# A change to a kernel

A Trainium2 kernel in raw Bass. Each change is traced through the code before it is run; then its result is given, and at the end why.

## The inputs

From the reference program:

~~~python
kernel_name = 'mk_vit_tower_postln_d2_tok_img512_r4_1fc5e0'
~~~

The reference program's inputs, by name, type and shape:

~~~text
x: float32 [32, 3, 96, 96]
L0_tok_W_main: float32 [64, 768]
L0_tok_b_main: float32 [64]
L0_tok_W_sx: float32 [16, 768]
L0_tok_b_sx: float32 [16]
L0_tok_W_sy: float32 [16, 768]
L0_tok_b_sy: float32 [16]
L0_tok_ln_g: float32 [128]
L0_tok_ln_b: float32 [128]
L0_attn_ke_w1: float32 [128, 128]
L0_attn_ke_b1: float32 [128]
L0_attn_ke_w2: float32 [128, 64]
L0_attn_ke_b2: float32 [64]
L0_attn_qe_w1: float32 [128, 128]
L0_attn_qe_b1: float32 [128]
L0_attn_qe_w2: float32 [128, 64]
L0_attn_qe_b2: float32 [64]
L0_attn_amp_w: float32 [128, 64]
L0_attn_amp_b: float32 [64]
L0_attn_v_w: float32 [128, 128]
L0_attn_v_b: float32 [128]
L0_attn_ln_g: float32 [128]
L0_attn_ln_b: float32 [128]
L0_attn_out_w: float32 [128, 128]
L0_attn_out_b: float32 [128]
L0_ffn_gamma: float32 [128]
L0_ffn_beta: float32 [128]
L0_ffn_Wd: float32 [64, 128, 128]
L0_ffn_spline_bases: float32 [64, 128, 16]
L0_ffn_spline_slopes: float32 [64, 128, 16]
L0_ffn_Wu: float32 [64, 128, 128]
L0_ffn_scale: float32 [64]
L1_attn_W_qkvb: float32 [1544, 128]
L1_attn_W_o: float32 [128, 512]
L1_attn_ln_g: float32 [128]
L1_attn_ln_b: float32 [128]
L1_ffn_gate_w: float32 [8, 128]
L1_ffn_w1: float32 [8, 512, 128]
L1_ffn_w2: float32 [8, 128, 512]
L1_ffn_w3: float32 [8, 512, 128]
L1_ffn_sw1: float32 [512, 128]
L1_ffn_sw2: float32 [128, 512]
~~~

## The kernel

This version passes the check below. Parts that the changes do not touch are left out, as marked.

~~~python
from contextlib import ExitStack
import concourse.bass as bass
from concourse import mybir
from concourse.alu_op_type import AluOpType as ALU
F32 = mybir.dt.float32
BF16 = mybir.dt.bfloat16
I32 = mybir.dt.int32
U8 = mybir.dt.uint8
ACT = mybir.ActivationFunctionType
X = mybir.AxisListType.X
D = 128
NIMG, NPATCH = 32, 36
# ... lines 13 to 15 left out
NT = 9
N = NT * 128
# ... lines 18 to 21 left out
E0, E1 = 64, 8
GRID = 16
NH, HD = 8, 64
TURNS = 3 * HD + 1
INNER = 512
NOV = NT - 1
GRP = 4
TILES4 = [(0, 4), (4, 8), (8, 11)]
FIRST_CHUNKS = [(0, 1), (1, 2), (2, 4), (4, 6)]
# ... lines 31 to 37 stand in the diff
    at, o = {}, 0
    for n, w in CONST:
        at[n] = (o, o + w)
        o += w
    return at, o
CAT, NCONST = places()
def vit_kernel(nc, A, out, stop=99, dbg=None):
    with ExitStack() as ctx:
        def sb(name, shape, dt=F32):
            return ctx.enter_context(nc.sbuf_tensor(name, shape, dt))
        cst = sb("cst", [128, NCONST])
        C = {n: cst[:, a:b] for n, (a, b) in CAT.items()}
        rows = sb("rows", [128, len(ROWS) * 128])
        R = {n: rows[:, i * 128:(i + 1) * 128] for i, n in enumerate(ROWS)}
        scale_row = sb("scale_row", [128, E0])
# ... lines 53 to 56 left out
        tab = regA[:, 0:4096]
        tab_hi = regA[:, 4096:6144].bitcast(BF16)
        tab_lo = regA[:, 6144:8192].bitcast(BF16)
        regW = sb("regW", [128, 2 * E0 * 128])
        wd, wu = regW[:, 0:E0 * 128], regW[:, E0 * 128:]
        W1 = E1 * INNER
        w1, w3, w2 = regW[:, 0:W1], regW[:, W1:2 * W1], regW[:, 2 * W1:3 * W1]
        gate = sb("gate", [128, E1])
# ... lines 65 to 73 left out
        B = [ball[:, i * NI:(i + 1) * NI] for i in range(4)]
# ... lines 75 to 81 left out
        table_seen = sb("table_seen", [128, 2])
        zb = sb("zb", [128, 512], BF16)
        oneb = sb("oneb", [128, 128], BF16)
        trib = sb("trib", [128, 128], BF16)
        sgT = sb("sgT", [128, N], BF16)
        tsum = sb("tsum", [128, E0])
        csum = sb("csum", [128, 8])
        tsig8 = sb("tsig8", [128, E0], BF16)
        csigb = sb("csigb", [128, E0], BF16)
        key = sb("key", [128, NT, E0])
        kmax = sb("kmax", [128, NT])
        wtop = sb("wtop", [128, NT])
        oh = sb("oh", [128, NT, 2, E0], BF16)
        rk = sb("rk", [128, NT, E0])
        small = sb("small", [128, 16])
        srow = sb("srow", [128, E0])
        pos = sb("pos", [128, NT])
        ohs = sb("ohs", [128, N], BF16)
        k64 = sb("k64", [128, 6, E0])
        offs = sb("offs", [128, E0 + NOV], I32)
# ... lines 102 to 111 stand in the diff
        xT = regW[:, 8192:8192 + N]
        halves = regW[:, 9344:10880].rearrange("p (n s x) -> p n s x", n=2, s=2)
        graw = [regW[:, a:a + 1560].rearrange("p (t h x) -> p t h x", h=NH, x=65) for a in (10880, 12440)]
# ... lines 115 to 118 left out
        homes = [attw[:, 0:512], tokw[:, 1024:1536], sgT[:, 0:1024].bitcast(F32), ohs[:, 0:1024].bitcast(F32),
# ... lines 120 to 143 left out
        ps = ctx.enter_context(nc.psum_tensor("ps", [128, 4096], F32))
        def bank(b, n=512, p=128):
            return ps[0:p, b * 512:b * 512 + n]
        S = {}
# ... lines 148 to 150 left out
        sems("in_const", "in_first", "in_rows", "in_tok0", "in_tok1", "in_tok2", "in_tok3", "in_patches1", "in_patches2", "in_wd", "in_wu", "in_att", "in_tab", "in_qkv", "in_heads", "in_ffn", "in_ffn2", "stored")
        sems("dve_step", "pool_step", "consts_made", "pads_zero", "var_ready", "rstd_ready")
        sems("tok_ps", "tok_own", "tok_used", "h0_ready", "job_ps", "job_act", "job_dve", "minus_abs", "z_exp", "ln_ready", "phase_held", "sines", "kq_ready",
# ... lines 154 to 160 stand in the diff
             "o_ps", "o_done", "o_recip", "o_scaled", "ot_ps", "ot_done", "y_ps", "y_done", "l1_step")
        sems("h3_ready", "h3T_ready", "gate_ps", "s1_ps", "s1_used", "sh_ps", "sh_early_ps", "sh_early_done", "sh_added", "up_ps", "silu_done", "g_done",
             "y1_ps", "y1_copied", "ov_up_ready", "ov_down_ready", "h3T_ps", "top_ready", "wtop_exp")
        block = ctx.enter_context(nc.Block())
        count = {}
        HG = E0 // 2 // GRP
        LG = NOV // GRP
        def window_starts(eng, a, n):
            return nc.values_load_multi_w_load_instructions(
                offs[0:1, a:a + n], engines=[eng.engine], min_val=0, max_val=N,
                skip_runtime_bounds_check_because="slots, from counts of the N tokens, or N for the padding")[1]
# ... lines 172 to 175 left out
        def post(ins, name):
            ins.then_inc(S[name], 1)
            count[name] = count.get(name, 0) + 1
        def done(eng, ins, name):
            post(ins, name)
            eng.wait_ge(S[name], count[name])
# ... lines 182 to 188 left out
        JOB = {(what, g): n for n, (what, g, _) in enumerate(JOBS)}
# ... lines 190 to 202 left out
        BLOCKS = [slice(32 * i, 32 * i + 32) for i in range(4)]
        GROUPS = [(0, 3), (3, 6), (6, 9)]
        GROUP = [g for g, (a, b) in enumerate(GROUPS) for _ in range(a, b)]
# ... lines 206 to 227 left out
        SHARED = [(i, *cg) for i, cg in enumerate([(c, g) for c in range(4) for g in range(2)] + [(c, 2) for c in range(4)])]
# ... lines 229 to 231 left out
            return 5 + n % 2 if n < 8 else (2, 6, 6, 7)[n - 8]
        def scaled_by_act(b):
            return sum(len(halves_) for t, halves_ in ACT_HALVES.items() if t <= b)
# ... lines 235 to 240 stand in the diff
        @block.sync
        def _(sp):
            def load(dst, src, name):
                sp.dma_start(dst, src).then_inc(S[name], 16)
# ... lines 245 to 256 left out
            load(scale_row[:], A["scale"].partition_broadcast(128), "in_const")
# ... lines 258 to 263 left out
            load(tab[0:E0, :], A["tab"], "in_tab")
            load(tab[E0:128, :], A["tab"], "in_tab")
            if stop > 3:
                for dst, n in ((sw1, "sw1"), (sw2, "sw2")):
                    load(dst, A[n], "in_ffn")
                sp.wait_ge(S["win_copied"], (HG + LG) * GRP)
                sp.wait_ge(S["upper_copied"], HG * GRP)
                sp.wait_ge(S["ov0_ready"], 1)
# ... lines 272 to 298 left out
        def _(pe):
# ... lines 300 to 444 left out
            wait_used(pe, JOB["z1T", 2])
            for t in range(NT):
                for i, w in enumerate((tsig8, csigb)):
                    last = nc.tensor.matmul(ps[:, t * E0:(t + 1) * E0], sgT[:, t * 128:(t + 1) * 128], w[:],
                                            start=(i == 0), stop=(i == 1))
            post(last, "key_ps")
            def position_rows(o):
                for j in range(NT):
                    last = nc.tensor.matmul(ps[:, o + j * 128:o + (j + 1) * 128], pos[:, j:j + 1].to_broadcast([128, 128]),
                                            I, start=True, stop=True)
                post(last, "rows_ps")
            def spare_products(n):
                for _ in range(n):
                    nc.tensor.matmul(ps[:, 3584:4096], oneb[:], zb[:], start=True, stop=True)
            def route_and_sort(E, r, dup, meanwhile=lambda: None):
                if r == 0:
                    spare_products(14)
                pe.wait_ge(S["oh_ready"], r + 1)
                split = min(NT, 512 // E)
                parts_of = [(a, b) for a, b in ((1, split), (split, NT)) if a < b]
                nc.tensor.matmul(ps[:, 0:E], trib[:], oh[:, 0, 0, 0:E], start=True, stop=True)
                for a, b in parts_of:
                    nc.tensor.matmul(ps[:, a * E:b * E], trib[:], oh[:, a:b, 0, 0:E], start=True, stop=False)
                for i in reversed(range(NT - 1)):
                    for a, b in parts_of:
                        a = max(a, i + 1)
                        if a < b:
                            nc.tensor.matmul(ps[:, a * E:b * E], oneb[:], oh[:, i, 0:1, 0:E].to_broadcast([128, b - a, E]),
                                             start=False, stop=(i == 0))
                M = dup * E
                for i in range(NT):
                    last = nc.tensor.matmul(ps[0:M, 1024:1025], oh[:, i, 0:dup, 0:E], oneb[:, 0:1],
# ... lines 477 to 479 left out
                cnt = small[0:E, 0:1]
                tri = C["triS"][0:E, 0:E]
                for d in range(dup):
                    nc.tensor.matmul(ps[d * E:d * E + E, 1536:1537], tri, cnt, start=True, stop=True)
                post(nc.tensor.matmul(ps[:, 2048:2048 + E], cnt.to_broadcast([E, 128]), tri, start=True, stop=True), "start_ps")
                meanwhile()
                for j in range(NT):
                    if j == 3:
                        pe.wait_ge(S["route_cols"], r + 1)
                        o = 512
                        late, late128, last_slot = small[0:E, 3:4], small[0:E, 4:5], small[0:E, 5:6]
                        nc.tensor.matmul(ps[0:NOV, o:o + E], late.to_broadcast([E, NOV]), C["triI"][0:E, 0:E], start=True, stop=True)
                        nc.tensor.matmul(ps[0:NOV, o + 64:o + 64 + E], late.to_broadcast([E, NOV]), tri, start=True, stop=True)
                        nc.tensor.matmul(ps[0:NOV, o + 128:o + 128 + E], last_slot.to_broadcast([E, NOV]), I[0:E, 0:E],
                                         start=True, stop=False)
                        post(nc.tensor.matmul(ps[0:NOV, o + 128:o + 128 + E], late128.to_broadcast([E, NOV]), tri,
                                              start=False, stop=True), "late_ps")
                    if j == 6:
                        pe.wait_ge(S["pair_cols"], r + 1)
                        for c in range(2):
                            last = nc.tensor.matmul(ps[0:1, 512 + c * 128:512 + c * 128 + NOV], small[0:NOV, 9 + c:10 + c],
                                                    I[0:NOV, 0:NOV], start=True, stop=True)
                        post(last, "pairs_ps")
                    if j == NT - 1 and r == 1:
                        pe.wait_ge(S["pairs_ready"], 2)
                        pe.wait_ge(S["s1_used"], 9)
                        position_rows(0)
                    n = r * NT + j
                    pe.wait_ge(S["perm_made"], n + 1)
                    if j == 0:
                        pe.wait_ge(S["parts_mid"], r + 1)
                    pieces = [(j, 0), (j, 1), (j, 2)]
                    if j < 2:
# ... lines 513 to 522 left out
            def unsort(r, i):
# ... lines 524 to 527 left out
                for s_ in range(NT):
                    if i == 0:
                        pe.wait_ge(S["unperm_made"], r * NT + s_ + 1)
                    last = nc.tensor.matmul(ps[:, o:o + 128], unperm[s_][:, i * 128:(i + 1) * 128], yrows[:, s_, :],
                                            start=(s_ == 0), stop=(s_ == NT - 1))
                post(last, "unsort_ps")
            def expert_windows(w, late, p):
                for g in range(2 * HG + LG):
                    late_group, up = g >= 2 * HG, g < 2 * HG and g % 2
                    a = g - HG if late_group else g // 2
                    first_window = g * GRP if late_group else up * E0 // 2 + a * GRP
                    at = window_starts(pe, first_window, GRP)
                    if a >= 2 or p > 0:
                        if up:
                            pe.wait_ge(S["upper_copied"], (p * HG + a - 1) * GRP)
                        else:
                            pe.wait_ge(S["win_copied"], (p * (HG + LG) + a - 1) * GRP)
                    if g == 2 * HG:
                        pe.wait_ge(S["ov0_ready"], p + 1)
                    for i in range(GRP):
                        e = first_window + i
                        wt = w[:, e * 128:(e + 1) * 128] if e < E0 else late[:, (e - E0) * 128:(e - E0 + 1) * 128]
# ... lines 550 to 593 stand in the diff
            if stop == 3:
                for i in range(4, NT):
                    unsort(0, i)
                return
# ... lines 598 to 611 left out
            def next_unit(*what):
                n = UNIT[what]
                assert n == count.get("unit_ps", 0)
# ... lines 615 to 843 left out
            pe.wait_ge(S["posrow_ready"], 2)
            def up(k):
# ... lines 846 to 849 left out
                if k >= E1:
                    pe.wait_ge(S["ov_up_ready"], k - E1 + 1)
# ... lines 852 to 857 left out
            def down(k):
# ... lines 859 to 861 left out
                if k >= E1:
                    pe.wait_ge(S["ov_down_ready"], k - E1 + 1)
# ... lines 864 to 874 left out
            pe.wait_ge(S["y1_copied"], E1 + NOV)
# ... lines 876 to 879 left out
            pe.wait_ge(S["accs_copied"], 2)
# ... lines 881 to 883 left out
        def _(act):
            act.wait_ge(S["pool_step"], 1)
            nc.scalar.activation(table_seen[:, 0:1], mhalf[:, 0:1], ACT.Gelu)
            act.wait_ge(S["in_first"], 32)
            def own_channels(g):
                a, b = TILES4[g]
                act.wait_ge(S["tok_ps"], 2 * g + 2)
                post(nc.scalar.activation(B[1][:, a * PI:b * PI], ps[:, 2 * g * 512:2 * g * 512 + (b - a) * PI], ACT.Identity,
                                          bias=Cc["tok_bias"]), "tok_own")
# ... lines 893 to 928 left out
            for g, (a, b) in enumerate(TILES4):
                for i in range(2):
                    act.wait_ge(S["phase_held"], 2 * g + i + 1)
                    v = B[3 + i][:, a * PI:b * PI]
                    post(nc.scalar.activation(v, v, ACT.Sin, bias=C["sin_bias"], scale=C["sin_scale"]), "sines")
            act.wait_ge(S["in_tab"], 32)
            nc.scalar.activation(tab_hi, tab, ACT.Copy).then_inc(S["tab_high"], 1)
            for g in range(3):
                columns("rnT", g, B[1], ACT.Identity, scale=Cc["ln_g"], bias=Cc["ln_b"])
            view = B[0][:, 0:N].rearrange("p (q b) -> p b q", b=NIMG)
            for g, (a, b) in enumerate(TILES4):
                o = wait_full(act, "h1T", g)
                n = min(3 * b, NIMG) - 3 * a
                post(nc.scalar.activation(view[:, 3 * a:3 * a + n, :],
                                          ps[:, o:o + n * NPATCH].rearrange("p (b q) -> p b q", q=NPATCH), ACT.Copy), "job_act")
            for g, (a, b) in enumerate(TILES9):
                o = wait_full(act, "h1B", g)
                post(nc.scalar.activation(HB[:, a:b, :], ps[:, o:o + (b - a) * 128].rearrange("p (t d) -> p t d", d=128), ACT.Copy),
# ... lines 947 to 949 left out
            for g, (a, b) in enumerate(TILES9):
                o = wait_full(act, "z1T", g)
                post(nc.scalar.activation(sgT[:, a * 128:b * 128], ps[:, o:o + (b - a) * 128], ACT.Sign,
                                          scale=Cc["gamma"], bias=Cc["beta"]), "job_act")
            def part_copies(r, src, between=lambda: None):
                act.wait_ge(S["z1_ready" if r == 0 else "h3_ready"], 3 if r == 0 else NT)
                flat = src[:, 0:NT, :].rearrange("p t d -> p (t d)")
                nc.scalar.activation(parts[0], flat, ACT.Copy).then_inc(S["parts_high"], 1)
                between()
                act.wait_ge(S["parts_rest"], r + 1)
                nc.scalar.activation(parts[1], rest, ACT.Copy).then_inc(S["parts_mid"], 1)
            part_copies(0, HA)
            for k in range(8):
                c = slice(512 * k, 512 * k + 512)
                act.wait_ge(S["tab_rest"], k + 1)
                nc.scalar.activation(tab_hi[E0:128, c], tab[E0:128, c], ACT.Copy)
                nc.scalar.activation(tab_lo[:, c], tab[:, c], ACT.Copy).then_inc(S["tab_low"], 1)
            def posrow(r, o):
# ... lines 968 to 984 stand in the diff
            act.wait_ge(S["perm_used"], NT)
            act.wait_ge(S["pairs_ready"], 1)
# ... lines 987 to 1005 stand in the diff
            post(nc.scalar.activation(HB[:, 0:NT, :], HB[:, 0:NT, :], ACT.Copy, scale=2.0), "twice_ready")
            act.wait_ge(S["in_heads"], 16)
            for c in (slice(0, 2), slice(HD, HD + 1)):
                nc.scalar.activation(w_heads[:, :, c], w_heads[:, :, c], ACT.Copy, scale=-1.0).then_inc(S["edges_ready"], 1)
            if stop == 3:
                return
            def relu_parts(g, h, side):
# ... lines 1013 to 1016 left out
                nc.scalar.activation(halves[:, k % 2, 0, :], unit_at(n, 0, 384), ACT.Relu).then_inc(S["relu_done"], 1)
                nc.scalar.activation(halves[:, k % 2, 1, :], unit_at(n, 0, 384), ACT.Relu, scale=-1.0).then_inc(S["relu_done"], 1)
            def copy_gram(g, h):
# ... lines 1020 to 1023 left out
                nc.scalar.activation(graw[g % 2][:, :, h, :], bank(G_BANK, 195).rearrange("p (t x) -> p t x", x=65),
                                     ACT.Copy).then_inc(S["gram_used"], 1)
            def copy_sums(g, half):
# ... lines 1027 to 1029 left out
                nc.scalar.activation(sumsT[:], unit_at(n, 0, 384), ACT.Copy).then_inc(S["sums_copied"], 1)
            def delta_of(b):
# ... lines 1032 to 1034 left out
                nc.scalar.activation(d[:, :, 64], hscs[:, b, 1, :], ACT.Copy)
                nc.scalar.activation(d[:, :, 0:64], by_head(bank(E_BANK[b])), ACT.Copy).then_inc(S["delta_done"], 1)
            def scale_outputs(b):
                upto(act, "ot_ps", b if b < 4 else b - 2)
                for h in ACT_HALVES[b]:
                    act.wait_ge(S["o_recip"], scaled_by_act(b - 1) + ACT_HALVES[b].index(h) + 1)
                    for i in range(4):
                        o = O_BANK[b][h] * 512 + i * 65
                        last = nc.scalar.activation(by_head(outs[PLACE[b]])[:, 4 * h + i, :], ps[:, o:o + 64], ACT.Copy,
                                                    scale=hscs[:, b, 5, 4 * h + i:4 * h + i + 1])
                    last.then_inc(S["o_scaled"], 1)
            def outputs_T(b):
                act.wait_ge(S["ot_ps"], b + 1)
                upto(act, "y_ps", b if b < 4 else b - 2)
                nc.scalar.activation(outT[PLACE[b]], bank(O_BANK[b][0]), ACT.Copy).then_inc(S["ot_done"], 1)
# ... lines 1050 to 1057 left out
            def shared_up(n):
                _, c, g = SHARED[n]
# ... lines 1060 to 1063 left out
            for g in range(3):
                for h in range(NH):
# ... lines 1066 to 1072 left out
                    if g == 0 and h == 2:
                        act.wait_ge(S["beta_ps"], 1)
                        nc.scalar.activation(beta[:], bank(XT_BANK[1], NT * NH).rearrange("p (t h) -> p t h", h=NH),
                                             ACT.Sigmoid).then_inc(S["beta_done"], 1)
# ... lines 1077 to 1115 left out
            def early_shared(n):
                a, b, o = ((0, 4, 3072), (4, 6, 3840))[n]
                act.wait_ge(S["sh_early_ps"], n + 1)
                post(nc.scalar.activation(sh_early[:, a * 128:b * 128], ps[:, o:o + (b - a) * 128], ACT.Copy), "sh_early_done")
            part_copies(1, HB, lambda: early_shared(0))
            early_shared(1)
            shared_up(8)
            shared_up(9)
            posrow(1, 0)
            act.wait_ge(S["perm_used"], 2 * NT)
            post(nc.scalar.activation(B[4][:, 0:N].rearrange("p (g n) -> p g n", g=3),
                                      ps[:, 1536:3072].rearrange("p (g n) -> p g n", g=3)[:, :, 0:384], ACT.Copy), "sorted_ready")
            shared_up(10)
            shared_up(11)
            starts, places = [], []
# ... lines 1131 to 1135 left out
            def result(k):
                if k % 4 == 0:
                    starts[:] = window_starts(act, k, 4)
# ... lines 1139 to 1141 left out
                post(nc.scalar.activation(B[5][:, bass.ds(starts[k % 4], 128)], ps[:, 2048 + (k % 2) * 512:2176 + (k % 2) * 512],
                                          ACT.Copy), "y1_copied")
            def late_down(k):
                if k == E1:
                    places[:] = late_weights(act, 0, NOV, (E1 - 1) * INNER)
                post(nc.scalar.activation(ov1[:, k % 2, 2, :], w2[:, bass.ds(places[k - E1], INNER)], ACT.Copy), "ov_down_ready")
            silu(0)
            for k in range(1, E1 + NOV):
                silu(k)
                result(k - 1)
                if E1 <= k + 1 < E1 + NOV:
                    late_down(k + 1)
            result(E1 + NOV - 1)
# ... lines 1155 to 1158 left out
        def _(pool):
            done(pool, nc.gpsimd.memset(mhalf[:], -0.5), "pool_step")
            nc.gpsimd.memset(zb[:], 0.0).then_inc(S["consts_made"], 1)
            nc.gpsimd.memset(oneb[:], 1.0).then_inc(S["consts_made"], 1)
            def inv_sqrt(p, a, b):
                n = count.get("rstd_ready", 0) + 1
# ... lines 1165 to 1172 left out
            nc.gpsimd.memset(B5u, 0.0).then_inc(S["upper_ready"], 1)
# ... lines 1174 to 1181 left out
            pool.wait_ge(S["pairs_ready"], 1)
            at = late_weights(pool, 0, NOV, (E0 - 1) * 128)
            for w, dst in ((wd, ov_wd), (wu, ov_wu)):
# ... lines 1185 to 1190 stand in the diff
            def unsort(n0):
                for i in range(NT):
                    tile_inv_sqrt(n0 + i + 1, i)
            pool.wait_ge(S["accs_copied"], 1)
            for s_, sign in ((0, 1.0), (1, -1.0)):
                nc.gpsimd.memset(featT[:, :, s_, :, 32], sign).then_inc(S["signs_set"], 1)
            unsort(0)
            for b, k in NORMS:
                if k == 0:
                    pool.wait_ge(S["y_ps"], b + 1)
                    nc.gpsimd.tensor_tensor(HA[:, b, :], HA[:, b, :], R["l1_b"], ALU.add).then_inc(S["hb_ready"], 1)
                tile_inv_sqrt(NORM[b, k], b)
            if stop > 4:
                pool.wait_ge(S["sh_early_done"], 2)
                pool.wait_ge(S["perm_used"], 2 * NT)
                post(nc.gpsimd.tensor_tensor(HB[:, 0:6, :], HB[:, 0:6, :], sh_early.rearrange("p (t d) -> p t d", d=128), ALU.add),
# ... lines 1207 to 1209 left out
        def _(dve):
            def step(ins):
                done(dve, ins, "dve_step")
            def norm_stats(src, p, a, b):
                for i in range(a, b):
                    last = nc.vector.bn_stats(stats[0:p, i, :], src[0:p, i, :])
# ... lines 1216 to 1219 left out
                post(nc.vector.tensor_scalar(rstd[0:p, a:b], mv[0:p, a:b, 1], EPS, None, ALU.add), "var_ready")
                return count["var_ready"]
            def norm_scaled(src, dst, p, a, b, n):
# ... lines 1223 to 1299 left out
            nc.vector.tensor_copy(trib[:], C["triS"]).then_inc(S["consts_made"], 1)
# ... lines 1301 to 1397 left out
            def part_low(r):
                dve.wait_ge(S["parts_mid"], r + 1)
                nc.vector.tensor_tensor(parts[2], rest, parts[1], ALU.subtract).then_inc(S["parts_low"], 1)
# ... lines 1401 to 1410 left out
            def perm_to(r, a, b):
                for j in range(a, b):
# ... lines 1413 to 1417 left out
                    post(nc.vector.tensor_scalar(perms[j % 4], C["slot"], pos[:, j:j + 1], None, ALU.is_equal), "perm_made")
                    if r == 0 and j < 8:
# ... lines 1420 to 1422 left out
                        nc.vector.tensor_tensor(tab[:, c], tab[:, c], tab_hi[:, c], ALU.subtract).then_inc(S["tab_rest"], 1)
            def route(E, r, dup, weight):
# ... lines 1425 to 1431 left out
                step(nc.vector.tensor_tensor(rk[:, :, 0:E], ps[:, 0:NT * E].rearrange("p (t e) -> p t e", e=E),
                                             srow[:, 0:E].unsqueeze(1).to_broadcast([128, NT, E]), ALU.add))
                step(nc.vector.tensor_tensor(rk[:, :, 0:E], rk[:, :, 0:E], oh[:, :, 0, 0:E], ALU.mult))
                step(nc.vector.tensor_reduce(pos[:], rk[:, :, 0:E], X, ALU.add))
# ... lines 1436 to 1439 left out
                step(nc.vector.tensor_scalar(k64[0:E, 0, 0:8], C["tile_end"][0:E, :], small[0:E, 0:1], None, ALU.is_lt, ALU.add,
                                             accum_out=small[0:E, 3:4]))
                step(nc.vector.tensor_scalar(small[0:E, 4:5], small[0:E, 3:4], 128.0, None, ALU.mult))
                done(dve, nc.vector.tensor_scalar(small[0:E, 5:6], small[0:E, 2:3], -128.0, None, ALU.add), "route_cols")
                perm_to(r, 3, 5)
                dve.wait_ge(S["late_ps"], r + 1)
                kc = C["kcol"][0:NOV, :]
                o = 512
                in_k = k64[0:NOV, 0, 0:E]
                step(nc.vector.tensor_scalar(in_k, ps[0:NOV, o:o + E], kc, None, ALU.is_le))
                step(nc.vector.scalar_tensor_tensor(in_k, ps[0:NOV, o + 64:o + 64 + E], kc, in_k, ALU.is_le, ALU.subtract))
                step(nc.vector.scalar_tensor_tensor(k64[0:NOV, 1, 0:E], ps[0:NOV, o + 128:o + 128 + E], C["k128"][0:NOV, :], in_k,
                                                    ALU.subtract, ALU.mult, accum_out=small[0:NOV, 11:12]))
                step(nc.vector.scalar_tensor_tensor(k64[0:NOV, 2, 0:E], C["expert1"][0:NOV, 0:E], 1.0, in_k, ALU.mult, ALU.mult,
                                                    accum_out=small[0:NOV, 12:13]))
                step(nc.vector.tensor_scalar(small[0:NOV, 8:9], small[0:NOV, 12:13], 0.0, float(N), ALU.is_equal, ALU.mult))
                step(nc.vector.tensor_tensor(small[0:NOV, 10:11], small[0:NOV, 11:12], small[0:NOV, 8:9], ALU.add))
                step(nc.vector.tensor_scalar(small[0:NOV, 8:9], small[0:NOV, 12:13], 1.0, 0.0, ALU.subtract, ALU.max))
                done(dve, nc.vector.tensor_scalar(small[0:NOV, 9:10], small[0:NOV, 8:9], float(weight), None, ALU.mult), "pair_cols")
                perm_to(r, 5, NT)
                dve.wait_ge(S["pairs_ps"], r + 1)
                nc.vector.tensor_copy(offs[0:1, 0:E], srow[0:1, 0:E])
                nc.vector.tensor_copy(offs[0:1, E:E + NOV], ps[0:1, 640:640 + NOV])
                done(dve, nc.vector.tensor_copy(ovx[0:1, :], ps[0:1, 512:512 + NOV]), "pairs_ready")
                if r == 0:
# ... lines 1465 to 1473 stand in the diff
            def tile_stats(buf, i):
                step(nc.vector.bn_stats(stats[:, i, :], buf[:, i, :]))
                step(nc.vector.bn_aggr(mv[:, i, :], stats[:, i, :]))
                post(nc.vector.tensor_scalar(rstd[:, i:i + 1], mv[:, i, 1:2], EPS, None, ALU.add), "tile_var")
            def tile_norm(buf, i, n):
                dve.wait_ge(S["tile_rstd"], n)
                return nc.vector.tensor_scalar(buf[:, i, :], buf[:, i, :], mv[:, i, 0:1], rstd[:, i:i + 1], ALU.subtract, ALU.mult)
            def unsort_and_norm(r, n0, name, between=lambda i: None):
                for i in range(NT):
                    dve.wait_ge(S["unsort_ps"], r * NT + i + 1)
                    o = (UNSORT_BANK[r] + i % 3) * 512
                    done(dve, nc.vector.scalar_tensor_tensor(HA[:, i, :], ps[:, o:o + 128], scl[:, i:i + 1], HB[:, i, :],
                                                             ALU.mult, ALU.add), "unsort_used")
                    tile_stats(HA, i)
                    if i:
                        post(tile_norm(HA, i - 1, n0 + i), name)
# ... lines 1490 to 1541 stand in the diff
                dve.wait_ge(S["relu_done"], 2 * k + low + 1)
                if r >= 6 and not low:
                    dve.wait_ge(S["gram_ps"], r - 5)
                    if side == 0:
                        dve.wait_ge(S["unit_ps"], UNIT["sum", (r - 6) // 8, (r - 6) % 8 // 4] + 1)
                ins = nc.vector.scalar_tensor_tensor(featT[:, r % 6, low, :, 0 if side else 33:32 if side else 65],
                                                     unit_at(n, 1, 384).rearrange("p (c t) -> p c t", t=32), 0.0,
                                                     halves[:, k % 2, low, :].rearrange("p (c t) -> p c t", t=32),
                                                     ALU.min if low else ALU.max, ALU.mult)
                if low:
                    post(ins, "unit_used")
# ... lines 1553 to 1559 left out
            def own(ins):
                own_steps[0] += 1
                ins.then_inc(S["l1_step"], 1)
                dve.wait_ge(S["l1_step"], own_steps[0])
            def query_sums(g, half):
# ... lines 1565 to 1567 left out
                post(nc.vector.tensor_scalar(hscs[:, a:b, 3, 4 * half:4 * half + 4],
                                             unit_at(n, 1, 384).rearrange("p (t i x) -> p t i x", t=3, i=4)[:, :, :, 0], 8.0 * EPS, None,
                                             ALU.mult), "unit_used")
# ... lines 1571 to 1594 left out
            def causal_scores(g):
                if g >= 2:
                    dve.wait_ge(S["o_ps"], 2 * GROUPS[g - 2][1])
                nc.vector.tensor_tensor(causal[g % 2].rearrange("p (t h) x -> p t h x", t=3), graw[g % 2][:, :, :, 33:65],
                                        C["maskT"].unsqueeze(1).unsqueeze(1).to_broadcast([128, 3, NH, 32]),
                                        ALU.mult).then_inc(S["scores_ready"], 1)
# ... lines 1601 to 1615 left out
            def outputs(b):
                hsc = hscs[:, b]
                for h in range(2):
# ... lines 1619 to 1628 left out
                    nc.vector.tensor_tensor(by_head(outs[PLACE[b]])[:, hs_, :], o[:, :, 0:64],
                                            hsc[:, 5, hs_].unsqueeze(2).to_broadcast([128, 4, 64]), ALU.mult).then_inc(S["o_done"], 1)
# ... lines 1631 to 1729 left out
            step(nc.vector.tensor_tensor(lg, lg, C["prefer"].unsqueeze(1).to_broadcast([128, NT, E1]), ALU.mult))
# ... lines 1731 to 1735 left out
            places = late_weights(dve, 0, NOV, (E1 - 1) * INNER)
# ... lines 1737 to 1755 left out
def pack(a):
# ... lines 1757 to 1789 left out
    o["cols"] = np.stack([cols[n] for n in COLS], axis=1)
    o["scale"] = a["L0_ffn_scale"]
    o["attw"] = np.concatenate([a["L0_attn_ke_w1"], a["L0_attn_qe_w1"], two(a["L0_attn_ke_w2"]), two(a["L0_attn_qe_w2"]),
# ... lines 1793 to 1795 left out
    tab = np.stack([a["L0_ffn_spline_bases"], a["L0_ffn_spline_slopes"]], axis=0)
    o["tab"] = tab.transpose(1, 3, 0, 2).reshape(E0, -1)
    w = a["L1_attn_W_qkvb"].reshape(NH, 3 * HD + 1, 128)
    q = np.arange(HD)
    turns = np.concatenate([np.roll(q, 2), np.roll(q, 1), q[-1:], q])
    o["qkw"] = np.concatenate([w[:, i * HD + turns].reshape(NH * TURNS, 128) for i in range(2)], axis=0).T
    o["vbw"] = np.concatenate([w[:, 2 * HD:3 * HD].reshape(NH * HD, 128), w[:, 3 * HD]], axis=0).T
# ... lines 1803 to 1806 left out
    o["w2"] = a["L1_ffn_w2"].reshape(E1, 128, 4, 128).transpose(3, 0, 2, 1).reshape(128, -1)
# ... lines 1808 to 1810 left out
    i, j = np.arange(128)[:, None], np.arange(128)[None, :]
# ... lines 1812 to 1817 left out
    c["slot"] = np.broadcast_to(np.arange(N), (128, N))
    c["tile_end"] = np.broadcast_to(np.arange(1, 9) * 128, (128, 8))
    c["expert1"] = np.broadcast_to(np.arange(1, E0 + 1), (128, E0))
    c["invnorm"] = 1.0 / np.sqrt((np.arange(128) % NPATCH + 1) * 64.0)[:, None]
# ... lines 1822 to 1828 stand in the diff
    e = np.arange(E0)
    c["keybias"] = np.broadcast_to(-4096.0 * (e // 8) - e % 8, (128, E0))
    c["prefer"] = np.broadcast_to(8.0 - np.arange(E1), (128, E1))
    o["consts"] = np.concatenate([np.asarray(c[n], f) for n, _ in CONST], axis=1)
    return {k: np.ascontiguousarray(v, f) for k, v in o.items()}
def kernel(**inputs):
    import numpy as np
    from concourse import bacc
    from concourse.bass_utils import run_bass_kernel_spmd
    packed = pack({k: np.asarray(v) for k, v in inputs.items()})
# ... lines 1839 to 1843 left out
    return np.ascontiguousarray(got.reshape(4, NIMG, NT, D).transpose(1, 2, 0, 3).reshape(NIMG, NPATCH, D))
~~~

## The check

Each version is built for the chip and then run in the instruction-level simulator with its race detector on. The run must end, and the outputs must be finite and agree with the reference within bounds. A version can fail by a data race, a semaphore race, a deadlock, NaN or inf, wrong values, a read of memory that it has not written, or a refusal by the build. The simulator fills memory that was never written with NaN and refuses most reads of bytes that still belong to an earlier tile.

## Change 1, to the kernel above

~~~diff
--- before.py
+++ after.py
@@ -31,7 +31,7 @@
 TILES9 = [(0, 4), (4, 8), (8, 9)]
 CONST = [("ident", 128), ("maskimg", PI), ("maskU", 32), ("maskT", 32), ("triS", 128), ("triI", 128),
          ("slot", N), ("tile_end", 8), ("expert1", E0), ("invnorm", 1), ("sin_scale", 1), ("sin_bias", 1), ("kcol", 1), ("k128", 1),
-         ("slotcol", NT), ("keybias", E0), ("prefer", E1), ("one", 1), ("from_cell", GRID)]
+         ("slotcol", NT), ("keybias", E0), ("prefer", E1), ("one", 1), ("cell_end", GRID), ("fifteen", 1)]
 ROWS = ["tok_g", "tok_b", "v_b", "out_b", "l1_g", "l1_b"]
 COLS = ["tok_bias", "ke_b1", "qe_b1", "ke_b2", "qe_b2", "amp_b", "ln_g", "ln_b", "gamma", "beta"]
 def places():
@@ -102,10 +102,11 @@
         ovx = sb("ovx", [128, NOV], I32)
         hb = sb("hb", [128, 2, 128])
         scl = sb("scl", [128, NT])
-        masks = sb("masks", [128, 2, N], U8)
         upper = sb("upper", [128, N], U8)
         B5u = regA[:, 8192:8192 + N + 128]
         picked = regA[:, 0:2 * N].rearrange("p (v n) -> p v n", v=2)
+        below = [B[i][:, 0:N].bitcast(I32) for i in range(2)]
+        late_slots = sgT[0:E0, :]
         def by_head(t):
             return t.rearrange("p (h e) -> p h e", h=NH)
         featT = regA[:, 0:6 * 2 * 12 * 65].rearrange("p (r s c x) -> p r s c x", r=6, s=2, x=65)
@@ -154,7 +155,7 @@
              "retr_ready", "h1_ready", "z1_ready", "tab_rest", "y_final", "sig_ready", "key_ps")
         sems("parts_high", "parts_rest", "parts_mid", "parts_low", "oh_ready", "rank_ps", "cnt_ready", "start_ps", "route_cols", "rows_ps", "pair_cols", "late_ps", "slots_ready", "pairs_ps", "pairs_ready",
              "perm_made", "perm_used", "unperm_made", "unsort_ps", "unsort_used", "tile_var", "tile_rstd", "hb_ready", "twice_ready", "sorted_ready", "win_ps", "upper_ps", "win_copied", "upper_copied", "upper_ready", "merged", "u_ready", "cell_ready", "first_cells", "ov0_ready", "yT_ps",
-             "accs_copied", "hn_ready", "posrow_ready")
+             "accs_copied", "hn_ready", "posrow_ready", "late_slots", "late_row_ps", "upper_made", "frac_ready")
         sems("tab_split", "tab_high", "tab_low", "tab_ps", "tab_used", "mask_ready", "hs_ready", "h2_ready")
         sems("edges_ready", "unit_ps", "unit_used", "relu_done", "signs_set", "gram_ps", "gram_used", "sums_copied", "sums_ps", "beta_ps", "beta_done",
              "xT_ps", "xT_done", "scores_ready", "solved", "e_ps", "delta_done",
@@ -235,6 +236,8 @@
         def upto(eng, name, n):
             if n > 0:
                 eng.wait_ge(S[name], n)
+        def cell_place(n):
+            return (n + 2) % 4 * 1024
         def unit_at(n, i, w=512):
             o = UNIT_BANKS[n % 2][i] * 512
             return ps[:, o:o + w]
@@ -550,44 +553,57 @@
                         o = (2 * up + a % 2) * 512 + i * 128
                         last = nc.tensor.matmul(ps[:, o:o + 128], wt, B[4][:, bass.ds(at[i], 128)], start=True, stop=True)
                     post(last, "upper_ps" if up else "win_ps")
-                    if p == 1 and g == 5:
-                        position_rows(2048)
+                    if p == 0 and g == 7:
+                        pe.wait_ge(S["late_slots"], 1)
+                        pe.wait_ge(S["posrow_ready"], 1)
+                        for c0, c1 in ((0, 512), (512, 1024), (1024, N)):
+                            last = nc.tensor.matmul(ps[:, 2048 + c0:2048 + c1], oneb[0:E0, :], late_slots[:, c0:c1], start=True, stop=True)
+                        post(last, "late_row_ps")
             def columns_to_rows(r):
                 for t in range(NT):
                     last = nc.tensor.transpose(ps[:, 1536 + t * 128:1536 + (t + 1) * 128], B[5][:, t * 128:(t + 1) * 128], I)
                 post(last, "yT_ps")
             route_and_sort(E0, 0, 2, lambda: spare_products(17))
+            position_rows(4096 - N)
             pe.wait_ge(S["in_wd"], 16)
             pe.wait_ge(S["sorted_ready"], 1)
             pe.wait_ge(S["pads_zero"], 1)
             expert_windows(wd, ov_wd, 0)
             pe.wait_ge(S["tab_split"], 1)
             pe.wait_ge(S["slots_ready"], 1)
-            pe.wait_ge(S["hn_ready"], 1)
+            pe.wait_ge(S["upper_made"], 1)
             n = 0
-            for g in range(GRID):
+            for g in reversed(range(GRID)):
                 for c in range(3):
+                    if n == 2:
+                        pe.wait_ge(S["win_copied"], (HG + LG) * GRP)
+                        pe.wait_ge(S["upper_copied"], HG * GRP)
                     if 4 <= n < 7:
                         pe.wait_ge(S["first_cells"], n - 3)
                     if n >= 7:
                         pe.wait_ge(S["tab_used"], n - 6)
                     cols_ = slice(c * 384, (c + 1) * 384)
                     for v in range(2):
-                        o = (n % 4) * 1024 + v * 512
+                        o = cell_place(n) + v * 512
                         w = (g * 2 + v) * 128
                         nc.tensor.matmul(ps[:, o:o + 384], tab_hi[:, w:w + 128], ohs[:, cols_], start=True, stop=False)
                     for v in range(2):
-                        o = (n % 4) * 1024 + v * 512
+                        o = cell_place(n) + v * 512
                         w = (g * 2 + v) * 128
                         half = slice(v * E0, (v + 1) * E0)
                         last = nc.tensor.matmul(ps[:, o:o + 384], tab_lo[half, w:w + 128], ohs[half, cols_], start=False, stop=True)
                     post(last, "tab_ps")
                     n += 1
+            pe.wait_ge(S["tab_used"], 3 * GRID - 6)
+            for _ in range(24):
+                nc.tensor.matmul(ps[:, 2048:2560], oneb[:], zb[:], start=True, stop=True)
             pe.wait_ge(S["hs_ready"], 1)
             pe.wait_ge(S["in_wu"], 16)
             expert_windows(wu, ov_wu, 1)
-            pe.wait_ge(S["win_copied"], 2 * (HG + LG) * GRP)
+            spare_products(10)
+            pe.wait_ge(S["merged"], 2)
             columns_to_rows(0)
+            spare_products(5)
             pe.wait_ge(S["accs_copied"], 1)
             for i in range(4):
                 unsort(0, i)
@@ -968,17 +984,17 @@
                 act.wait_ge(S["rows_ps"], r + 1)
                 post(nc.scalar.activation(B[3][:, 0:N], ps[:, o:o + N], ACT.Copy), "posrow_ready")
             def copy_windows(p):
+                firsts = [g * GRP for g in range(HG)] + [E0 + g * GRP for g in range(LG)]
+                at = window_starts(act, firsts[0], GRP)
                 for g in range(HG + LG):
-                    if g == HG and p == 1:
-                        posrow(0, 2048)
-                    if g == HG:
-                        act.wait_ge(S["merged"], p + 1)
-                    at = window_starts(act, g * GRP if g < HG else E0 + (g - HG) * GRP, GRP)
                     act.wait_ge(S["win_ps"], p * (HG + LG) + g + 1)
                     for i in range(GRP):
                         o = (g % 2) * 512 + i * 128
-                        ins = nc.scalar.activation(B[5][:, bass.ds(at[i], 128)], ps[:, o:o + 128], ACT.Copy)
-                        done(act, ins, "win_copied")
+                        post(nc.scalar.activation(B[5][:, bass.ds(at[i], 128)], ps[:, o:o + 128], ACT.Copy), "win_copied")
+                        if i == 0 and g + 1 < HG + LG:
+                            following = window_starts(act, firsts[g + 1], GRP)
+                        act.wait_ge(S["win_copied"], count["win_copied"])
+                    at = following
             def rows_out(r):
                 act.wait_ge(S["yT_ps"], r + 1)
                 post(nc.scalar.activation(B[4][:, 0:N], ps[:, 1536:1536 + N], ACT.Copy), "accs_copied")
@@ -987,19 +1003,27 @@
             post(nc.scalar.activation(B[4][:, 0:N].rearrange("p (g n) -> p g n", g=3),
                                       ps[:, 1536:3072].rearrange("p (g n) -> p g n", g=3)[:, :, 0:384], ACT.Identity,
                                       scale=Cc["gamma"], bias=Cc["beta"]), "sorted_ready")
+            posrow(0, 4096 - N)
             copy_windows(0)
-            done(act, nc.scalar.activation(B[5][:, 0:N], B[5][:, 0:N], ACT.Sigmoid), "hn_ready")
-            post(nc.scalar.activation(B[2][:, 0:N], B[5][:, 0:N], ACT.Copy, scale=float(GRID)), "u_ready")
+            nc.scalar.activation(table_seen[:, 0:1], C["one"], ACT.Sigmoid)
             for c in range(3):
                 act.wait_ge(S["tab_ps"], c + 1)
-                o = c * 1024
+                o = cell_place(c)
                 post(nc.scalar.activation(picked[:, :, c * 384:(c + 1) * 384],
                                           ps[:, o:o + 1024].rearrange("p (v n) -> p v n", v=2)[:, :, 0:384], ACT.Copy), "first_cells")
-            act.wait_ge(S["cell_ready"], 1)
-            for g in range(1, GRID):
-                if g >= 3:
-                    act.wait_ge(S["tab_used"], 3 * (g - 2))
-                post(nc.scalar.activation(masks[:, g % 2, :], B[1][:, 0:N], ACT.Relu, bias=C["from_cell"][:, g:g + 1]), "mask_ready")
+            act.wait_ge(S["merged"], 1)
+            done(act, nc.scalar.activation(B[5][:, 0:N], B[5][:, 0:N], ACT.Sigmoid), "hn_ready")
+            up_to_15 = B[2][:, 0:N].bitcast(I32)
+            for k in range(1, GRID):
+                if k >= 3:
+                    act.wait_ge(S["tab_used"], 3 * (k - 2))
+                g = GRID - 1 - k
+                post(nc.scalar.activation(below[k % 2], B[5][:, 0:N], ACT.Relu, scale=-float(GRID * 2 ** 24),
+                                          bias=C["cell_end"][:, g:g + 1]), "mask_ready")
+                if k == 1:
+                    done(act, nc.scalar.activation(up_to_15, B[5][:, 0:N], ACT.Relu, scale=-float(GRID), bias=C["fifteen"]), "cell_ready")
+                if k == 2:
+                    post(nc.scalar.activation(B[2][:, 0:N], up_to_15, ACT.Copy, scale=-1.0 / GRID, bias=15.0 / GRID), "u_ready")
             act.wait_ge(S["hs_ready"], 1)
             copy_windows(1)
             rows_out(0)
@@ -1185,6 +1209,11 @@
                 for i in range(NOV):
                     last = nc.gpsimd.tensor_copy(dst[:, i * 128:(i + 1) * 128], w[:, bass.ds(at[i], 128)])
                 post(last, "ov0_ready")
+            h, near, frac = B[5][:, 0:N], B[2][:, 0:N], B[4][:, 0:N]
+            pool.wait_ge(S["u_ready"], 1)
+            done(pool, nc.gpsimd.tensor_tensor(frac, h, near, ALU.subtract), "pool_step")
+            done(pool, nc.gpsimd.tensor_scalar(near, frac, 0.0, 1.0 / GRID, ALU.is_lt, ALU.mult), "pool_step")
+            post(nc.gpsimd.tensor_tensor(frac, frac, near, ALU.add), "frac_ready")
             def tile_inv_sqrt(n, i):
                 pool.wait_ge(S["tile_var"], n)
                 post(nc.gpsimd.tensor_tensor(rstd[:, i:i + 1], rstd[:, i:i + 1], mhalf[:, 0:1], ALU.pow), "tile_rstd")
@@ -1465,9 +1494,12 @@
                     step(nc.vector.tensor_scalar(ohs[0:M, :], C["slot"][0:M, :], small[0:M, 1:2], None, ALU.is_ge))
                     done(dve, nc.vector.scalar_tensor_tensor(ohs[0:M, :], C["slot"][0:M, :], small[0:M, 2:3], ohs[0:M, :],
                                                              ALU.is_lt, ALU.mult), "slots_ready")
-            def make_unperm(r):
+                    step(nc.vector.tensor_scalar(small[0:E, 13:14], small[0:E, 1:2], 128.0, None, ALU.add))
+                    post(nc.vector.scalar_tensor_tensor(late_slots, C["slot"][0:E, :], small[0:E, 13:14], ohs[0:E, :],
+                                                        ALU.is_ge, ALU.mult), "late_slots")
+            def make_unperm(r, a=0, b=NT):
                 dve.wait_ge(S["posrow_ready"], r + 1)
-                for s_ in range(NT):
+                for s_ in range(a, b):
                     if s_ == NT - 1:
                         dve.wait_ge(S["yT_ps"], r + 1)
                     post(nc.vector.tensor_scalar(unperm[s_], B[3][:, 0:N], C["slotcol"][:, s_:s_ + 1], None, ALU.is_equal), "unperm_made")
@@ -1490,52 +1522,60 @@
                     between(i)
                 post(tile_norm(HA, NT - 1, n0 + NT), name)
             route(E0, 0, 2, 128)
+            def split_table(k):
+                c = slice(512 * k, 512 * k + 512)
+                dve.wait_ge(S["tab_low"], k + 1)
+                ins = nc.vector.tensor_tensor(tab_lo[:, c], tab[:, c], tab_lo[:, c], ALU.subtract)
+                if k == 7:
+                    post(ins, "tab_split")
             def copy_upper(p):
+                at = window_starts(dve, E0 // 2, GRP)
                 for g in range(HG):
-                    at = window_starts(dve, E0 // 2 + g * GRP, GRP)
                     dve.wait_ge(S["upper_ps"], p * HG + g + 1)
                     for i in range(GRP):
                         o = (2 + g % 2) * 512 + i * 128
-                        done(dve, nc.vector.tensor_copy(B5u[:, bass.ds(at[i], 128)], ps[:, o:o + 128]), "upper_copied")
-                    if p == 0:
-                        c = slice(512 * g, 512 * g + 512)
-                        dve.wait_ge(S["tab_low"], g + 1)
-                        last = nc.vector.tensor_tensor(tab_lo[:, c], tab[:, c], tab_lo[:, c], ALU.subtract)
-                        if g == HG - 1:
-                            post(last, "tab_split")
-                dve.wait_ge(S["win_copied"], (p * (HG + LG) + HG) * GRP)
+                        post(nc.vector.tensor_copy(B5u[:, bass.ds(at[i], 128)], ps[:, o:o + 128]), "upper_copied")
+                        if i == 0 and g + 1 < HG:
+                            following = window_starts(dve, E0 // 2 + (g + 1) * GRP, GRP)
+                        dve.wait_ge(S["upper_copied"], count["upper_copied"])
+                    at = following
+                    if p == 0 and g < 5:
+                        split_table(3 + g)
+                    if p == 0 and g == 5:
+                        dve.wait_ge(S["late_row_ps"], 1)
+                        post(nc.vector.scalar_tensor_tensor(upper[:], C["slot"], srow[:, E0 // 2:E0 // 2 + 1], ps[:, 2048:2048 + N],
+                                                            ALU.is_ge, ALU.is_gt), "upper_made")
+                dve.wait_ge(S["win_copied"], (p + 1) * (HG + LG) * GRP)
+                if p == 0:
+                    dve.wait_ge(S["upper_made"], 1)
                 post(nc.vector.copy_predicated(B[5][:, 0:N], upper[:], B5u[:, 0:N]), "merged")
-            step(nc.vector.tensor_scalar(upper[:], C["slot"], srow[:, E0 // 2:E0 // 2 + 1], None, ALU.is_ge))
+            for k in range(3):
+                split_table(k)
             dve.wait_ge(S["upper_ready"], 1)
             copy_upper(0)
-            dve.wait_ge(S["hn_ready"], 1)
-            u, lp, cell, fl = B[2][:, 0:N], B[4][:, 0:N], B[0][:, 0:N].bitcast(I32), B[1][:, 0:N]
-            step(nc.vector.tensor_scalar(cell, B[5][:, 0:N], float(GRID), None, ALU.mult))
-            step(nc.vector.tensor_copy(lp, cell))
-            dve.wait_ge(S["u_ready"], 1)
-            step(nc.vector.tensor_tensor(fl, lp, u, ALU.is_gt))
-            done(dve, nc.vector.tensor_tensor(fl, lp, fl, ALU.subtract), "cell_ready")
-            step(nc.vector.scalar_tensor_tensor(lp, fl, float(GRID - 1), u, ALU.min, ALU.subtract))
+            frac = B[4][:, 0:N]
             dve.wait_ge(S["first_cells"], 3)
             n = 0
-            for g in range(1, GRID):
-                m = masks[:, g % 2, :]
-                dve.wait_ge(S["mask_ready"], g)
+            for k in range(1, GRID):
+                dve.wait_ge(S["mask_ready"], k)
                 for c in range(3):
                     dve.wait_ge(S["tab_ps"], n + 4)
                     if n >= 3:
                         dve.wait_ge(S["tab_used"], n - 2)
-                    o = ((n + 3) % 4) * 1024
+                    o = cell_place(n + 3)
                     src = ps[:, o:o + 1024].rearrange("p (v n) -> p v n", v=2)[:, :, 0:384]
                     dst = picked[:, :, c * 384:(c + 1) * 384]
-                    post(nc.vector.copy_predicated(dst, m[:, c * 384:(c + 1) * 384].unsqueeze(1).to_broadcast([128, 2, 384]), src), "tab_used")
+                    m = below[k % 2][:, c * 384:(c + 1) * 384]
+                    post(nc.vector.copy_predicated(dst, m.unsqueeze(1).to_broadcast([128, 2, 384]), src), "tab_used")
                     n += 1
             dve.wait_ge(S["tab_used"], n)
-            step(nc.vector.tensor_tensor(lp, lp, picked[:, 1, :], ALU.mult))
-            done(dve, nc.vector.tensor_tensor(lp, picked[:, 0, :], lp, ALU.subtract), "hs_ready")
+            dve.wait_ge(S["frac_ready"], 1)
+            step(nc.vector.scalar_tensor_tensor(frac, picked[:, 1, :], float(GRID), frac, ALU.mult, ALU.mult))
+            done(dve, nc.vector.tensor_tensor(frac, picked[:, 0, :], frac, ALU.add), "hs_ready")
+            dve.wait_ge(S["ov0_ready"], 2)
+            make_unperm(0, 0, 5)
             copy_upper(1)
-            dve.wait_ge(S["ov0_ready"], 2)
-            make_unperm(0)
+            make_unperm(0, 5, NT)
             def product(g, h, side, low):
                 n, r = UNIT[SIDE[side], g, h], g * NH + h
                 k = 2 * r + side
@@ -1822,7 +1862,8 @@
     c["sin_scale"] = np.where(i < 64, -PI32, PI32)
     c["sin_bias"] = np.where(i < 64, PI32 / 2, 0.0)
     c["kcol"] = i
-    c["from_cell"] = np.broadcast_to(1.0 - np.arange(GRID), (128, GRID))
+    c["cell_end"] = np.broadcast_to((np.arange(GRID) + 1.0) * 2 ** 24, (128, GRID))
+    c["fifteen"] = i * 0 + 15
     c["k128"] = i * 128
     c["one"] = i * 0 + 1
     c["slotcol"] = np.arange(NT)[None, :] * 128 + i
~~~

### Trace

1. Hunks in diff order.
   - CONST: `from_cell` (16 columns) becomes `cell_end` (16), plus `fifteen` (1).
   - Buffers: `masks` goes. `below` is B[0], B[1] as I32. `late_slots` is `sgT[0:E0, :]`.
   - Semaphores: `late_slots`, `late_row_ps`, `upper_made`, `frac_ready`. New helper `cell_place`.
   - PE: `position_rows(4096 - N)` now follows the first sort; a late-row product goes to banks 4 to 6; the cells run in reverse at rotated places; filler products are added; the wait before `columns_to_rows(0)` is `merged` 2.
   - ACT: early `posrow`; window starts prefetched; late windows no longer wait for `merged`; integer masks; a rounded cell in B[2].
   - Pool: computes `frac` in B[4].
   - DVE: `late_slots`, `upper` from two comparisons, split table moved, a later merge, a fused final product, `make_unperm` in two pieces.
   - pack: `cell_end` and `fifteen`.

2. Space and constants. `masks` frees 2304 bytes per partition and one constant column adds 4. `cell_end` is `np.broadcast_to(..., (128, GRID))`; `i * 0 + 15` has the form of `one`. Both names are in CONST and in `c`. Closed.

3. Does the merge still give the right owner for each slot? HG = 8, LG = 2. A late window's start is `end - 128` less whole multiples of 128, from `last_slot`, `late128` and `C["k128"]`, so it stays inside its own expert. The late slots are `slot >= small[13]` (start + 128) times `ohs`, which is 1 within the expert. Summed over 64 partitions by `oneb[0:E0, :]`, they give 0 or 1. `upper = (slot >= srow[32]) > late_row` yields 1 for upper slots that are not late, and 0 for late or lower ones. B5u therefore supplies the first 128 slots of upper experts, while B[5] keeps every late slot. Late windows follow low windows on ACT, each waiting on `count["win_copied"]`. Closed.

4. Who orders the late row? DVE writes `late_slots` after the `slots_ready` wait; the key products that read sgT end at `key_ps`, before routing. PE at p = 0, g = 7 waits `late_slots` 1 and `posrow_ready` 1, then writes 2048..3199 in pieces of 512, 512 and 128, one bank each. DVE at g = 5 waits `late_row_ps`, which PE posts before upper group 4, so no cycle forms. PE waits `upper_made` before cell 0 writes banks 4 and 5. Column 13 of `small` is used by no printed line; the left-out lines cannot be checked.

5. Early position rows. PE writes 2944..4095 immediately after the sort. `sorted_ready` reads 1536..1919, 2048..2431 and 2560..2943. The bytes are disjoint, but block j = 0 lands at 2944..3071, in bank 5, which ACT also reads. ACT waits only for `perm_used` NT; PE waits for nothing. Is this a bank conflict? The Trainium skill's PSUM page says a TensorE write and a ScalarE read of one bank and quadrant at the same time collide even at disjoint columns. No semaphore separates them. On timing, j = 0 is the first product after the sort, whereas ACT must see the completion and read 768 columns of banks 3 and 4 (about 0.64 µs at 1.2 GHz) before reaching bank 5. A single 128-column product is likely finished by then. The hazard is possible rather than certain, and stays open. Later blocks use banks 6 and 7.

6. Does B[3] survive until `make_unperm`? ACT writes it after `perm_used` NT and `rows_ps`. Between there and `unperm`, the printed lines use B[0], B[1], B[2], B[4], B[5] and regA, never B[3]. PE overwrites banks 4 to 6 only after `posrow_ready` 1. Closed on the printed lines.

7. Prefetched starts. ACT loads its first group after `pairs_ready`; DVE has waited on it as well. At g = 0 the load of group 1 follows copy 0; the last group loads nothing and `at = following` goes unused. Only `offs` is read. PE's late group g = 16 has a = 8 and waits for 28 copies, which frees bank 0 from a = 6. `split_table` covers k = 0..2, then 3..7 at g = 0..4, and k = 7 posts `tab_split`. Closed.

8. Cells by hand. The places for n = 0, 1, 2, 3 are 2048, 3072, 0, 1024. Cells 0 and 1 avoid banks 0 to 3; n = 2 waits for 40 low and late copies and 32 upper ones. n = 4, 5, 6 wait `first_cells` 1, 2, 3 and reuse places 0, 1, 2's. n = 7 waits `tab_used` 1, which is cell 3's. The last, n = 47, waits 41, which is cell 43's. ACT copies the first cells before waiting for `merged`, and that merge needs copies and `upper_made`, all already posted, so nothing hangs. The 24 fillers use bank 4 after `tab_used` 42, which covers cell 44, the last at place 2048. Cells 45 to 47 are at 3072, 0 and 1024. Closed.

9. Mask values. Relu gives 2^24·((g+1) − 16h), at most 2^28 before the first overwritten cell is excluded, which fits int32. Near a boundary, could it round to zero? For h in [2^-5, 2^-4) the spacing is 2^-28, and times 2^28 that is 1; larger h gives more. The mask is therefore nonzero exactly where 16h < g+1. Starting from cell 15 and going down to 0, the last overwrite leaves floor(16h), or 15 at h = 1. `below[k % 2]` is rewritten at k only after `tab_used` 3(k−2). Closed.

10. Fraction. int32(Relu(15 − 16h)), whether rounded or truncated, gives `near` = cell/16 with the cell equal to the floor or one above it. Pool adds 1/16 where `frac` is negative. For h = 0.49: 15 − 7.84 = 7.16 becomes 7, `near` = 0.5, `frac` = −0.01, then 0.0525, which is 0.49 − 7/16. Above 15/16, Relu gives 0 and `near` = 15/16. The final `picked1 * 16 * frac + picked0` equals the former product with its two sign changes. ACT waits `cell_ready` before the in-place conversion; Pool waits `u_ready`.

11. B[4] and B[5] lifetimes. Pool writes B[4] after `u_ready`, behind `merged` 1 and all p = 0 windows. DVE waits `frac_ready` before `hs_ready`, so Pool's reads of B[5] precede ACT's second windows. Pool touches only SBUF, all fp32. Closed.

12. Second pass. DVE waits `ov0_ready` 2, posted by Pool before its `u_ready` wait, and builds five unperms before the windows. Their places are left out. The second merge waits for 80 copies, and PE waits `merged` 2 before transposing into banks 3 to 5. The remaining fillers use bank 7, away from the window and transpose banks.

13. Weighing. Masks, fraction, late slots, bank reuse and counts close. The riskiest new access is PE's block at 2944 beside ACT's read of bank 5: bytes are closed by `[:, :, 0:384]` ending at 2943, but the bank has no ordering, only a likely distance in time. If the check orders whole banks, it fails there first as a race. The forecast leans to a pass, with that reservation.

Verdict before the run: it passes the check (chance of passing: 66 in 100).

### Result

The version failed with a data race.

~~~text
PsumBankConflict: PSUM bank conflict (core 0): Activation READ(ps) and the earlier PE WRITE(ps) both use PSUM bank 5, partitions 0-31, and nothing orders them: the earlier instruction is PE instruction #444 and engine Activation is only synchronized with PE instructions through #443.
Prior Instruction I-656 :  PE Matmult out=[dt.float32@ps_set+2944:[[4096, 128], [1, 128]]] in=[dt.float32@cst_set:[[1884, 128], [1, 128]], dt.float32@pos_set:[[9, 128], [0, 128]]] start_tensor_calc=True stop_tensor_calc=True tile_size=(128, 128) tile_position=(0, 0) 
Current Instruction I-4901 : ACT Activation wait:S[pairs_ready]>=1 out=[dt.float32@ball_set+4752:[[7312, 128], [1, 1152]]] in=[dt.float32@ps_set+1536:[[4096, 128], [512, 3], [1, 384]], dt.float32@cols_set+9:[[10, 128], [1, 1]], dt.float32@cols_set+8:[[10, 128], [1, 1]], 0] func=ActivationFunctionType.Identity  update:S[sorted_ready]++1
~~~

## Trying a fix

Step 5 found this. PE #444 (I-656) is its j = 0 block at ps 2944, and I-4901 is the `sorted_ready` activation reading from 1536. Activation knows PE only through #443. PE must wait for `sorted_ready` before `position_rows`, which keeps the early posrow.

~~~diff
--- before.py
+++ after.py
@@ -565,7 +565,7 @@
                 post(last, "yT_ps")
             route_and_sort(E0, 0, 2, lambda: spare_products(17))
+            pe.wait_ge(S["sorted_ready"], 1)
             position_rows(4096 - N)
             pe.wait_ge(S["in_wd"], 16)
-            pe.wait_ge(S["sorted_ready"], 1)
             pe.wait_ge(S["pads_zero"], 1)
             expert_windows(wd, ov_wd, 0)
~~~

The wait puts every write to bank 5 after the activation that reads it. That activation needs only `perm_used` and `pairs_ready`, both reached without the position rows, and `posrow` follows it, so no cycle forms. No count or space changes. The late row already waits for `posrow_ready`. The main risk is a second fault hidden behind this one, perhaps in left-out buffer placements or in the rounding of the integer masks. Chance of passing: 82 in 100.

The patched version passed the check.

The run confirms that waiting for `sorted_ready` ahead of `position_rows(4096 - N)` clears the conflict and that no second fault was hidden behind it; the patched version was not run on a chip. The patch cures the fault by real order. The sort's own products still write bank 5 before the activation; the write that the wait puts after it is block 0 of the position rows. The line that posts `perm_used` is left out, so that no cycle forms rests on the run having ended. The patch gives up the overlap of all nine blocks with ACT's copy, though blocks 1 to 8 use banks 6 and 7. Issuing block 0 alone after the wait would also order this pair, but that was not run.

## Why change 1 failed

The rule that decides it is on the Trainium skill's PSUM page: different engines are kept apart by bank and quadrant, not by address, and a real overlap is an error with wrong data. Before the change `position_rows(2048)` stood in the second pass, behind PE's own wait for `sorted_ready`. Whether these two instructions overlap on a chip is not run; the write directly follows the sort and is likely finished first.

The trace in hindsight. Step 5 found the exact pair, then went wrong in its weighing. It wrote "No semaphore separates them" and went on to "A single 128-column product is likely finished by then". Step 13 built the pass on that with "If the check orders whole banks". Duration was taken as a substitute for order. Step 5 is also wrong that ACT waits only for `perm_used`: the code has `act.wait_ge(S["pairs_ready"], 1)` as well, but PE posts `pairs_ps` at j == 6 of the sort, before block 0, so that wait orders nothing here.

The check is stated to run with a race detector. 2944 // 512 = 5 and 2943 // 512 = 5, with no wait on either side that orders block 0 against the copy, was already enough to forecast a failure before the run. The estimate of 0.64 µs bears on harm to a chip, not on the detector.

The recounted cell places, copy counts and `tab_used` values in steps 7 and 8 hold, and the patched version passed with them unchanged.

To carry over. When a product moves earlier on the PE queue, divide its first and last columns by 512 to find the banks that it spans, and require an order, by a wait or a chain of waits, against every other engine's access to those banks in the same 32-partition quadrants. A likely gap in time, or disjoint columns, does not supply that order.
